# A change to a kernel

A Trainium2 kernel in raw Bass. Each change is traced through the code before it is run; then its result is given, and at the end why.

## The inputs

From the reference program:

~~~python
kernel_name = 'mk_gps_d1_gnn_r8_8b9cd9'
~~~

The reference program's inputs, by name, type and shape:

~~~text
x: float32 [6250, 512]
src: int32 [100000]
dst: int32 [100000]
L0_gnn_W_self: float32 [512, 512]
L0_gnn_W_neigh: float32 [512, 512]
L0_gnn_bias: float32 [512]
L0_gnn_gamma: float32 [512]
L0_gnn_beta: float32 [512]
L0_mix_w_qkv: float32 [1536, 512]
L0_mix_w_out: float32 [512, 512]
L0_mix_b_out: float32 [512]
L0_ffn_gate_w: float32 [8, 512]
L0_ffn_gate_b: float32 [8]
L0_ffn_sw1: float32 [2, 256, 512]
L0_ffn_sb1: float32 [2, 256]
L0_ffn_sw2: float32 [2, 512, 256]
L0_ffn_sb2: float32 [2, 512]
L0_ffn_rw1: float32 [8, 256, 512]
L0_ffn_rb1: float32 [8, 256]
L0_ffn_rw2: float32 [8, 512, 256]
L0_ffn_rb2: float32 [8, 512]
~~~

## The kernel

This version passes the check below. Parts that the changes do not touch are left out, as marked.

~~~python
from contextlib import ExitStack
import concourse.bass as bass
from concourse import mybir
ALU = mybir.AluOpType
ACT = mybir.ActivationFunctionType
AX_X = mybir.AxisListType.X
F32 = mybir.dt.float32
F16 = mybir.dt.float16
I32 = mybir.dt.int32
U32 = mybir.dt.uint32
N, D = 6250, 512
E_EDGES = 100000
T = 125
NT = N // T
G = 2
NG = NT // G
GT = G * T
KC = D // 128
SLOTS = 17
SPAN = SLOTS * 128
EPAD = E_EDGES + SPAN
EP, EC = 125, E_EDGES // 125
NE, FE = 8, 256
NS = 2
# ... lines 25 to 30 stand in the diff
SPLIT = 9
NEWTON = 3
# ... lines 33 to 36 left out
KVQ, SN, GW, W1, W2, HB, MH, KBOUND = range(8)
FFB = 4 * KC * FE
HELD = 4
OVER = NS + NE - HELD
def gps_layer_kernel(nc, x, edges, dst_flat, w_kv, w_q, w_sn, w_out, w_gate, w_1, w_2, b_1, b_2, rows, gate_b, out):
    table = nc.dram_tensor("table", [N, 2 * D], F16).ap()
    xnt = nc.dram_tensor("xnt", [NG, 128, 2 * KC * GT], F16).ap()
    x2d = nc.dram_tensor("x2d", [NG, 128, G * D], F32).ap()
# ... lines 45 to 51 stand in the diff
            return ctx.enter_context(nc.sbuf_tensor(name, shape, dt))
        names = """
            dst_in kv_in q_in sn_in wg_in ff_in0 ff_in1 small_in wout_in
            consts iota_set ident_set
            mx_done mx_turned mx_spread mx_scale w_conv_hi w_conv_lo ff_out ff_back
# ... lines 57 to 61 left out
            xt_in xg_in q_ps q_neg q_exp q_relu q_phi q_u den_ps q_den q_rec q_hat q_hi q_lo
            e_in0 e_in1 gathered_a0 gathered_a1 gathered_b0 gathered_b1 onehot0 onehot1
# ... lines 64 to 70 stand in the diff
        sem = {n: ctx.enter_context(nc.semaphore(n)) for n in names}
        def pair(name):
# ... lines 73 to 75 left out
        blocks = sb("Wff", [128, NS + NE + 1, FFB], F16)
        Wff = blocks[:, 1:NS + NE + 1]
# ... lines 78 to 84 stand in the diff
        beta_bc = sb("beta_bc", [128, D], F32)
        gateb_bc = sb("gateb_bc", [128, NE], F32)
        ident = sb("ident", [128, 128], F32)
        blk = sb("blk", [128, 128], F32)
        ones = sb("ones", [128, 1], F32)
        ones16 = sb("ones16", [128, 1], F16)
        half = sb("half", [128, 1], F32)
        tiny = sb("tiny", [128, 1], F32)
        zeros16 = sb("zeros16", [1, D], F16)
# ... lines 94 to 97 left out
        ohs = sb("ohs", [128, SLOTS * T + SLOTS * T % 2], F16)
        ohc = [sb(f"ohc{j}", [128, T], F16) for j in range(G)]
        no_nodes = ohs[:, 0:2 * NE * CAP // 128].bitcast(I32)
        after = ohs[0:T, 0:2 * 3 * 2 * NT].bitcast(F32).rearrange("p (r n) -> p r n", r=3)
        row2 = ohs[0:T, 2 * 6 * NT:2 * 6 * NT + 2 * 64].bitcast(F32).rearrange("p (r n) -> p r n", r=4)
        mx = sb("mx", [128, 24], F32)
        mg = sb("mg", [128, 8], F32)
# ... lines 105 to 118 left out
        dg = sb("dg", [T, 2, 2], F32)
# ... lines 120 to 128 left out
        chosen = sb("chosen", [T, 2, NE], F16)
        before = sb("before", [T, NE], F16)
        place = sb("place", [T, 2, NE], F32)
# ... lines 132 to 138 stand in the diff
        pos = pos_all[0:T]
        yi = [sb(f"yi{b}", [128, 4], I32) for b in range(2)]
# ... lines 141 to 144 left out
        idx = sb("idx", [128, 4], I32)
        sched2 = sb("sched2", [T, 16], I32)
        RING = SLOTS * 2 * D // 2
        region1 = sb("region1", [128, RING], F32)
        ring = [over[:, 0:2 * RING].rearrange("p (s n) -> p s n", s=SLOTS),
                region1[:, :].bitcast(F16).rearrange("p (s n) -> p s n", s=SLOTS)]
# ... lines 151 to 157 stand in the diff
            v = region[0:parts, at[0]:at[0] + words]
            at[0] += words
            assert at[0] <= region.shape[1]
            return v if dt == F32 else v.bitcast(dt)
# ... lines 162 to 174 left out
        ysb = carve(region1, 2 * D).rearrange("p (c n) -> p c n", c=2)
# ... lines 176 to 179 left out
        region2 = sb("region2", [128, 11168], F32)
# ... lines 181 to 191 left out
        d_i = first_i.bitcast(I32)
        junk = carve(region2, EC)
        n_i = junk.bitcast(I32)
        diag = carve(region2, 8, parts=8)
        largest = carve(region2, 1, parts=8)
        thr_col = carve(region2, 1)
# ... lines 198 to 203 stand in the diff
        xTg = carve(region2, 2 * KC * GT, F16).rearrange("p (s k n) -> p s k n", s=2, k=KC)
        qe = carve(region2, KC * GT).rearrange("p (k n) -> p k n", k=KC)
        hh = carve(region2, G * D)
        qr = hh[:, 0:KC * GT].rearrange("p (k n) -> p k n", k=KC)
        hh = hh[0:T, :].rearrange("p (j n) -> p j n", j=G)
        qh = carve(region2, 2 * KC * GT, F16).rearrange("p (s k n) -> p s k n", s=2, k=KC)
# ... lines 210 to 223 left out
        bank = [ctx.enter_context(nc.psum_tensor(f"bank{b}", [128, 512], F32)) for b in range(8)]
# ... lines 225 to 245 left out
        raw_sn = region2[:, 4096:8192]
        halves_sn = [slice(h * KC * D, (h + 1) * KC * D) for h in range(2)]
        wlist = [(raw_k, Wk.rearrange("p s k n -> p s (k n)"), KVQ),
# ... lines 249 to 255 stand in the diff
        edge_row = bank[2][0:1, 128:128 + NT + 2]
        def of_ff(b, h):
            lo = h * half_ff
            return Wff[:, b, lo:lo + half_ff].rearrange("p (s n) -> p s n", s=2)
        wmm = nc.tensor.matmul
# ... lines 261 to 264 left out
        def past(i):
            return not isinstance(i, int) or i > 0
        def of(eng, value):
            return value if isinstance(value, int) else eng.to_reg(value)
        block = ctx.enter_context(nc.Block())
        @block.sync
        def _(sp):
            def nodes(i):
                for j in range(G):
                    if past(i):
                        sp.wait_ge(sem["ln_out"], 2 * i + j - 1)
                    sp.dma_start(xa[j][0:T16], x[bass.ds(i * GT + j * T, T16), :]).then_inc(pair("x_in")[j], 16)
                    sp.dma_start(xa[j][T16:T], x[bass.ds(i * GT + j * T + T16, T - T16), :]).then_inc(pair("x_in")[j], 16)
# ... lines 278 to 285 left out
            sp.dma_start(raw_q, w_q).then_inc(sem["q_in"], 16)
# ... lines 287 to 293 stand in the diff
            sp.dma_start(raw_sn, w_sn).then_inc(sem["sn_in"], 16)
# ... lines 295 to 314 left out
            for n in range(OVER):
# ... lines 316 to 319 left out
                part = slice(b * FFB, (b + 1) * FFB)
# ... lines 321 to 323 left out
            def edge_steps(g, j):
# ... lines 325 to 327 left out
                lo = sp.value_load(rounds[0:1, j, bass.ds(g, 1)], min_val=0, max_val=4000)
                hi = sp.value_load(rounds[0:1, j, bass.ds(g + 1, 1)], min_val=1, max_val=4000)
                with sp.Fori(lo, hi) as r:
# ... lines 331 to 333 left out
                    off = nc.s_assert_within((first + (r - lo) * SPAN) * 2, 0, 2 * E_EDGES,
# ... lines 335 to 354 left out
                sp.dma_start(x2d[bass.ds(i, 1), :, :].rearrange("a p n -> (a p) n"), x2_all.rearrange("p j n -> p (j n)")).then_inc(sem["x2_out"], 16)
# ... lines 356 to 358 left out
                sp.dma_start(table2[bass.ds(i * G * 128, G * 128), :].rearrange("(j p) n -> p j n", j=G), tab2_all).then_inc(sem["rows2_out"], 16)
                sp.wait_ge(sem["tt_sb"], 2 * i + 2)
                sp.dma_start(x2t[bass.ds(i, 1), :, :].rearrange("a p n -> (a p) n"), tT.rearrange("p s k n -> p (s k n)")).then_inc(sem["x2t_out"], 16)
# ... lines 362 to 379 left out
            group(NG - 2, NG - 3, NG - 1, None)
# ... lines 381 to 414 stand in the diff
            def load_turned(i, b, used=True):
                if used:
                    sp.wait_ge(sem["d_f1"], 2 * i - 2)
                sp.dma_start(tTd[b].rearrange("p s k n -> p (s k n)"), x2t[bass.ds(i, 1), :, :].rearrange("a p n -> (a p) n")).then_inc(pair("dt_in")[b], 16)
            def load_x2(i, b, used=True):
                if used:
                    sp.wait_ge(sem["d_res"], 2 * i - 2)
                sp.dma_start(acc[b].rearrange("p j n -> p (j n)"), x2d[bass.ds(i, 1), :, :].rearrange("a p n -> (a p) n")).then_inc(pair("dx_in")[b], 16)
# ... lines 423 to 434 left out
        def _(pool):
            pool.memset(ident[:], 0.0).then_inc(sem["ident_set"], 1)
            pool.memset(blk[:], 0.0).then_inc(sem["ident_set"], 1)
            pool.wait_ge(sem["ident_set"], 2)
            pool.affine_select(out=ident[:], in_=ident[:], compare_op=ALU.not_equal, fill=1.0, base=0,
                               pattern=[[-1, 128]], channel_multiplier=1).then_inc(sem["ident_set"], 1)
            for h in range(2):
                pool.wait_ge(sem["ident_set"], 3 + h)
                pool.memset(blk[64 * h:64 * h + 64, 64 * h:64 * h + 64], 1.0).then_inc(sem["ident_set"], 1)
            pool.wait_ge(sem["ident_set"], 5)
            pool.iota(iota_i[:], [[1, T]], base=0, channel_multiplier=0).then_inc(sem["ident_set"], 1)
            pool.memset(tri[:], 1.0).then_inc(sem["ident_set"], 1)
# ... lines 447 to 455 stand in the diff
                    pool.dma_start(table[bass.ds(i * GT + j * T, T), :], tab[b][j]).then_inc(pair("tab_out")[j], 16)
# ... lines 457 to 488 left out
            pool.indirect_dma_start(
                out=d_i[0:NT + 1, :], out_offset=None, in_=dst_flat[0:E_EDGES].rearrange("(p c) -> p c", p=EP),
                in_offset=bass.IndirectOffsetOnAxis(ap=start_i[0:NT + 1, :].bitcast(U32), axis=0),
            ).then_inc(sem["edge_rows"], 16)
            rows_b(1, 1)
            with pool.Fori(1, (NG - 3) // 2) as m:
                for b in range(2):
# ... lines 496 to 501 stand in the diff
                lo = pool.value_load(rounds[0:1, j, bass.ds(g, 1)], min_val=0, max_val=4000)
                hi = pool.value_load(rounds[0:1, j, bass.ds(g + 1, 1)], min_val=1, max_val=4000)
                with pool.Fori(lo, hi) as r:
                    edges_in, rows_free = pool.to_reg((r + 1) * 16), pool.to_reg(r + 1)
                    pool.wait_ge(sem["consts"], 1)
                    pool.wait_ge(pair("e_in")[j], edges_in)
                    pool.wait_ge(pair("agg_half")[j], rows_free)
                    for s in range(SPLIT):
                        pool.indirect_dma_start(
                            out=ring[j][:, s, :], out_offset=None, in_=table,
                            in_offset=bass.IndirectOffsetOnAxis(ap=ebuf[j][:, 2 * s:2 * s + 1].bitcast(U32), axis=0),
                        ).then_inc(pair("gathered_a")[j], 16)
                    pool.wait_ge(sem["consts"], 1)
                    pool.wait_ge(pair("agg_ps")[j], rows_free)
                    for s in range(SPLIT, SLOTS):
                        pool.indirect_dma_start(
# ... lines 518 to 533 stand in the diff
            pool.wait_ge(sem["xt_out"], 16 * NG)
# ... lines 535 to 541 stand in the diff
            gathers(2, 1)
# ... lines 543 to 555 stand in the diff
                for c in range(2):
                    rows_free = of(pool, 2 * r - 1 + c)
                    pool.wait_ge(sem["consts"], 1)
                    if past(r):
                        pool.wait_ge(sem["ct_ps"], rows_free)
                    pool.indirect_dma_start(
                        out=tg[:, c, :], out_offset=None, in_=table2,
                        in_offset=bass.IndirectOffsetOnAxis(ap=idx[:, 2 * turn + c:2 * turn + c + 1].bitcast(U32), axis=0),
                    ).then_inc(sem["g_in"], 16)
            pool.wait_ge(sem["sched2_set"], 1)
            total = pool.value_load(sched2[0:1, NE:NE + 1], min_val=2 * NE, max_val=400)
            pool.wait_ge(sem["ix_in"], 16)
# ... lines 568 to 573 left out
                    pool.wait_ge(sem["consts"], 1)
                    pool.wait_ge(sem["ix_in"], list_in)
# ... lines 576 to 578 left out
            pool.wait_ge(sem["consts"], 1)
            pool.wait_ge(sem["y_st"], all_out)
            last_in = pool.to_reg((total + 1) // 2 * 64 + 32)
            pool.wait_ge(sem["consts"], 1)
            pool.wait_ge(sem["g_in"], last_in)
            pool.wait_ge(sem["x2_out"], 16 * NG)
            pool.wait_ge(sem["x2t_out"], 16 * NG)
            for k in range(NS):
                pool.dma_start(sb2[:, k, :], b_2[NE + k:NE + k + 1, :].partition_broadcast(T)).then_inc(sem["b2_in"], 16)
            def chosen_rows(i, b, used=True):
# ... lines 589 to 593 left out
                pool.wait_ge(sem["consts"], 1)
                pool.wait_ge(sem["yi_set"], slots_in)
                for j in range(G):
                    for k in range(2):
                        pool.indirect_dma_start(
                            out=yr[b][:, j, k, :], out_offset=None, in_=yd,
                            in_offset=bass.IndirectOffsetOnAxis(ap=yi[b][:, 2 * j + k:2 * j + k + 1].bitcast(U32), axis=0),
                        ).then_inc(pair("yg_in")[b], 16)
            pool.wait_ge(sem["pos_set"], 2)
# ... lines 603 to 609 left out
        def _(act):
# ... lines 611 to 678 left out
            act.wait_ge(sem["disp_set"], 1)
            act.dma_start(yd[MINS * CH:MAXS * CH, :].rearrange("(p r) (h n) -> p (r h) n", p=128, h=2),
                          no_nodes.bitcast(F32)[:, None, 0:D // 2].broadcast_to([128, (MAXS - MINS) * CH // 128 * 2, D // 2])).then_inc(sem["yd_zero"], 16)
# ... lines 682 to 695 left out
                        act.wait_ge(sem["rows2_out"], 16 * i)
# ... lines 697 to 703 left out
                        act.wait_ge(sem["x2t_out"], 16 * i)
                    act.activation(tT[:, :, :, both(j)], parts16(j, T), ACT.Copy).then_inc(sem["tt_sb"], 1)
            def gate(i):
                act.wait_ge(sem["gate_dve"], GATE_STEPS * i + 6)
                if past(i):
                    act.wait_ge(sem["gate_dve"], GATE_STEPS * (i - 1) + 11)
# ... lines 710 to 752 left out
            act.wait_ge(sem["agg_end"], NT)
            act.wait_ge(sem["sched2_set"], 1)
# ... lines 755 to 759 left out
            def step(e, r):
# ... lines 761 to 769 left out
                if past(r):
                    act.wait_ge(sem["cp_ps"], 2 * r + 1)
                act.activation(hTc[:, 0], gelc, ACT.Copy, scale=sg[:, HB:HB + 1]).then_inc(sem["c_hi"], 1)
            def store_rows(n):
# ... lines 774 to 780 stand in the diff
                hi = act.value_load(sched2[0:1, e + 1:e + 2], min_val=2 * e + 2, max_val=400)
                step(e, lo)
                if e:
                    store_rows(lo)
                with act.Fori(lo + 1, hi) as r:
# ... lines 786 to 808 left out
            act.wait_ge(sem["x2_out"], 16 * NG)
            act.wait_ge(sem["rows2_out"], 16 * NG)
            act.wait_ge(sem["x2t_out"], 16 * NG)
# ... lines 812 to 819 left out
        def _(pe):
            pe.wait_ge(sem["consts"], 8)
            pe.wait_ge(sem["ident_set"], 6)
            pe.wait_ge(sem["disp_set"], 4)
# ... lines 824 to 834 left out
            def turn(i, b):
# ... lines 836 to 917 left out
            for p in range(KC):
                last = wmm(bank[1][:, p:p + 1], kacc[:, 128 * p:128 * p + 128], ones[0:T, :], start=True, stop=True, skip_group_check=True)
# ... lines 920 to 922 left out
            for p in range(KC):
                c = slice(128 * p, 128 * p + 128)
# ... lines 925 to 945 stand in the diff
                            pe.wait_ge(pair("gathered_b")[j], (r + 1) * (16 * (SLOTS - SPLIT)))
                        for part in range(2):
                            last = wmm(bank[6][0:T, :], oh[j][:, s, :], ring[j][:, s, part * D:(part + 1) * D],
                                       start=False, stop=False, skip_group_check=True)
                            if s == SPLIT and part == 0:
                                last.then_inc(pair("ring_in")[j], 1)
                        if s == SPLIT - 1:
                            last.then_inc(pair("agg_half")[j], 1)
                    last.then_inc(pair("agg_ps")[j], 1)
                wmm(bank[6][0:T, 0:1], zeros16[0:1, 0:T], zeros16[0:1, 0:1], start=False, stop=True, skip_group_check=True).then_inc(sem["agg_end"], 1)
# ... lines 956 to 973 left out
                pe.wait_ge(sem["gate_dve"], GATE_STEPS * i + 9)
# ... lines 975 to 981 left out
            def group(i, prev, nxt):
# ... lines 983 to 995 left out
                    pe.wait_ge(sem["gate_dve"], GATE_STEPS * (prev - 1) + 12)
# ... lines 997 to 1001 left out
                for j in range(G):
# ... lines 1003 to 1013 left out
                    if j == 0:
                        if prev is not None:
                            turn_normalised(prev)
                            pe.wait_ge(sem["tt_sb"], 2 * prev + 2)
                        for c in range(2):
                            pe.wait_ge(sem["q_u"], 4 * i + 2 * c + 2)
                            for k in range(2):
# ... lines 1021 to 1027 stand in the diff
                pe.wait_ge(sem["mh_done"], 1)
                pe.wait_ge(sem["q_hi"], 2 * i + 2)
# ... lines 1030 to 1049 left out
                group(i, i - 1, i + 1)
            group(NG - 1, NG - 2, None)
# ... lines 1052 to 1060 stand in the diff
                pe.nop().then_inc(sem["rows_landed"], 1)
                if past(r):
                    pe.wait_ge(sem["ct_act"], r)
                    pe.wait_ge(sem["ct_dve"], r)
                for c in range(2):
                    for part in range(2):
# ... lines 1067 to 1082 left out
            def project(e, n):
                pe.wait_ge(sem["c_hi"], n)
                pe.wait_ge(sem["c_lo"], n)
                for j in range(2):
                    pe.wait_ge(sem["y_sb"], 2 * n + j)
                    for c in range(2):
                        m = slice(128 * j, 128 * j + 128)
# ... lines 1090 to 1092 left out
            turn_rows(0)
            for e in range(NE):
# ... lines 1095 to 1101 stand in the diff
                    project(e - 1, lo)
                with pe.Fori(lo + 1, hi) as r:
# ... lines 1104 to 1155 left out
        def _(dve):
            tt, ts, stt = dve.tensor_tensor, dve.tensor_scalar, dve.scalar_tensor_tensor
            for t, v in ((ones, 1.0), (ones16, 1.0), (half, -0.5), (tiny, 1e-8), (zeros16, 0.0), (ones16w, 1.0), (mx, 0.0), (before, 0.0)):
                dve.memset(t[:], v).then_inc(sem["consts"], 1)
            dve.memset(no_nodes, 0).then_inc(sem["disp_set"], 1)
            dve.memset(pos_all[:], 0).then_inc(sem["pos_set"], 1)
            dve.wait_ge(sem["pos_set"], 1)
            for n, loaded in enumerate(("kv_in", "q_in")):
                dve.wait_ge(sem[loaded], 16)
                dve.tensor_reduce(mx[:, n:n + 1], wlist[n][0], AX_X, ALU.max, apply_absolute_value=True).then_inc(sem["mx_done"], 1)
            dve.wait_ge(sem["mx_done"], 2)
            dve.tensor_reduce(mg[:, KVQ:KVQ + 1], mx[:, 0:2], AX_X, ALU.max).then_inc(sem["mx_done"], 1)
            dve.wait_ge(sem["ident_set"], 6)
            dve.tensor_copy(iota_f[:], iota_i[:]).then_inc(sem["iota_set"], 1)
            dve.wait_ge(sem["iota_set"], 1)
            dve.tensor_copy(iota_e[:], iota_f[:, 0:NE]).then_inc(sem["iota_set"], 1)
            dve.wait_ge(sem["iota_set"], 2)
            ts(eoff[:], iota_e[:], float(CAP), None, ALU.mult).then_inc(sem["disp_set"], 1)
            dve.wait_ge(sem["ident_set"], 9)
            dve.tensor_copy(ident16[:], ident[:]).then_inc(sem["disp_set"], 1)
            dve.tensor_copy(tri16[:], tri[:]).then_inc(sem["disp_set"], 1)
# ... lines 1177 to 1183 stand in the diff
                dve.tensor_reduce(largest[0:cols, :], bank[b][0:cols, 0:128], AX_X, ALU.max).then_inc(sem["mx_done"], 1)
                dve.wait_ge(sem["mx_done"], (4, 20, 21)[n - 1])
                ts(diag[0:cols, 0:cols], ident[0:cols, 0:cols], largest[0:cols, :], None, ALU.mult).then_inc(sem["mx_spread"], 1)
# ... lines 1187 to 1190 left out
            def scales(cols, sm, n):
                ts(ma[:, cols], ma[:, cols], 2.0 ** -40, None, ALU.max).then_inc(sm, 1)
                dve.wait_ge(sm, n + 1)
                ts(mp[:, cols].bitcast(I32), ma[:, cols].bitcast(I32), 0x7F800000, None, ALU.bitwise_and).then_inc(sm, 1)
                dve.wait_ge(sm, n + 2)
                ts(sg[:, cols].bitcast(I32), mp[:, cols].bitcast(I32), -1.0, float((127 + 14 + 127) << 23), ALU.mult, ALU.add).then_inc(sm, 1)
# ... lines 1197 to 1205 left out
                    dve.wait_ge(sem["consts"], 1)
# ... lines 1207 to 1211 left out
            def normal(i, src, ready, done, f):
                base = NORM_STEPS * i
# ... lines 1214 to 1218 left out
                    dve.wait_ge(sem["consts"], 1)
# ... lines 1220 to 1259 left out
            def rows_b(i):
# ... lines 1261 to 1267 left out
                if i == MAX_AT:
                    dve.wait_ge(sem["mx_done"], 17)
                    for grp in (W1, W2):
                        dve.tensor_reduce(mg[:, grp:grp + 1], of_halves[:, grp - W1, :], AX_X, ALU.max).then_inc(sem["mx_done"], 1)
                if i == CONV0 + 4:
                    dve.wait_ge(sem["wout_in"], 32)
                    tt(beta_bc[0:T, :], beta_bc[0:T, :], Mf[0:T, 0, :], ALU.add).then_inc(sem["beta_set"], 1)
# ... lines 1275 to 1278 left out
                    low_ff(i - 1 - CONV0, 1)
                if i == 1:
# ... lines 1281 to 1287 stand in the diff
                    edge_count()
                    dve.wait_ge(sem["ff_in0"], 32 * first_ff)
                if ABS0 <= i < ABS0 + NS + NE:
# ... lines 1291 to 1293 left out
                    dve.tensor_reduce(of_halves[:, :, b], raw_ff[b], AX_X, ALU.max, apply_absolute_value=True).then_inc(sem["mx_done"], 1)
# ... lines 1295 to 1326 left out
                dve.wait_ge(sem["iota_set"], 4)
# ... lines 1328 to 1404 left out
            def onehots(g, j):
                t = 2 * g + j
                made_in = pair("onehot")[j]
                lo = dve.value_load(rounds[0:1, j, bass.ds(g, 1)], min_val=0, max_val=4000)
                hi = dve.value_load(rounds[0:1, j, bass.ds(g + 1, 1)], min_val=1, max_val=4000)
                value = of(dve, 4 + t)
                dve.wait_ge(sem["consts"], 1)
                dve.wait_ge(sem["iota_set"], value)
                with dve.Fori(lo, hi) as r:
                    dve.wait_ge(pair("e_in")[j], (r + 1) * 16)
                    dve.wait_ge(pair("agg_ps")[j], r + 1)
                    tt(oh[j], iota_f[:, None, :].broadcast_to([128, SLOTS, T]),
                       ebuf[j][:, 1:2 * SLOTS:2][:, :, None].broadcast_to([128, SLOTS, T]), ALU.is_equal).then_inc(made_in, 1)
                    dve.wait_ge(made_in, 6 * r + 1)
                    with nc.allow_low_precision("counts of at most 17 are whole numbers in float16"):
                        tt(halves, oh[j][:, 0:8, :], oh[j][:, 8:16, :], ALU.add).then_inc(made_in, 1)
                        for n, left in enumerate((4, 2, 1)):
                            made = of(dve, 6 * r + 2 + n)
                            dve.wait_ge(sem["consts"], 1)
                            dve.wait_ge(made_in, made)
                            tt(halves[:, 0:left, :], halves[:, 0:left, :], halves[:, left:2 * left, :], ALU.add).then_inc(made_in, 1)
                        made = of(dve, 6 * r + 5)
                        dve.wait_ge(sem["consts"], 1)
                        dve.wait_ge(made_in, made)
                        tt(ohc[j][:], halves[:, 0, :], oh[j][:, SLOTS - 1, :], ALU.add).then_inc(made_in, 1)
# ... lines 1430 to 1439 stand in the diff
            dve.wait_ge(sem["ctx_ps"], 2 * NG + 1)
            dve.wait_ge(sem["beta_set"], 1)
            for b in range(2, KC):
                ts(Mf[:, b, :], bank[4 + b][:, :], sv[:, S_CX:S_CX + 1], None, ALU.mult).then_inc(sem["cx_sb"], 1)
            dve.wait_ge(sem["ksum_ps"], 1)
            ts(ksum[:], bank[1][:, 0:KC], 1e-30, None, ALU.max).then_inc(sem["ksum_sb"], 1)
            dve.wait_ge(sem["ksum_sb"], 1)
# ... lines 1447 to 1456 stand in the diff
               ALU.mult).then_inc(sem["ctx_sb"], 1)
            for p in range(KC):
                dve.wait_ge(sem["m_ps"], p + 1)
                ts(Mf[:, p, :], bank[2 + p][:, :], kinv[:, p:p + 1], None, ALU.mult).then_inc(sem["mf_set"], 1)
            dve.wait_ge(sem["mf_set"], KC)
            dve.tensor_reduce(mg[:, MH:MH + 1], Mf.rearrange("p k n -> p (k n)"), AX_X, ALU.max,
                              apply_absolute_value=True).then_inc(sem["mf_max"], 1)
# ... lines 1464 to 1468 left out
            scales(slice(MH, MH + 1), sem["mh_scale"], 0)
# ... lines 1470 to 1474 left out
            dve.memset(x2_all[96:128], 0.0).then_inc(sem["x2_pad"], 1)
            dve.memset(tab2_all[96:128], 0.0).then_inc(sem["x2_pad"], 1)
            dve.wait_ge(sem["x2_pad"], 2)
# ... lines 1478 to 1481 left out
            def gate(i):
                done, base = sem["gate_dve"], GATE_STEPS * i
# ... lines 1484 to 1487 left out
                dve.wait_ge(sem["consts"], 1)
# ... lines 1489 to 1492 left out
                dve.wait_ge(sem["consts"], 1)
# ... lines 1494 to 1502 left out
                dve.wait_ge(done, base + 8)
                tt(chosen[:], choice[:, :, 0, :], choice[:, :, 1, :], ALU.add).then_inc(done, 1)
                dve.wait_ge(sem["gate_exp"], 4 * i + 4)
                dve.reciprocal(gs[:, :, 2:3], gs[:, :, 1:2]).then_inc(done, 1)
                dve.wait_ge(done, base + 10)
                tt(wk[:, bass.ds(2 * i, 2), :], ew[:], gs[:, :, 2:3].broadcast_to([T, G, 2]), ALU.mult).then_inc(done, 1)
            def places(i):
                done, base = sem["gate_dve"], GATE_STEPS * i
                dve.wait_ge(sem["pos_ps"], i + 1)
                tt(place[:], bank[3][0:T, 0:16].rearrange("p (j e) -> p j e", j=G),
                   eoff[0:T, None, :].broadcast_to([T, G, NE]), ALU.add).then_inc(done, 1)
                dve.wait_ge(done, base + 12)
                tt(placed[:], choice[:], place[:, :, None, :].broadcast_to([T, G, 2, NE]), ALU.mult).then_inc(done, 1)
# ... lines 1516 to 1530 stand in the diff
                    dve.wait_ge(sem["q_ps"], 2 * i + c + 1)
                    if past(i):
                        dve.wait_ge(sem["q_lo"], 2 * i)
                        dve.wait_ge(sem["q_hi"], 2 * i)
                    ts(qe[:, cc, :], two(4 + c), sv[:, S_Q:S_Q + 1], 0.0, ALU.mult, ALU.min).then_inc(sem["q_neg"], 1)
                for j in range(G):
                    dve.wait_ge(sem["mt_hi"], 2 * i + j + 1)
                    tt(mT[:, 1, :, both(j)], four(2 + j), mT[:, 0, :, both(j)], ALU.subtract).then_inc(sem["mt_lo"], 1)
                for c in range(2):
# ... lines 1540 to 1542 left out
                    tt(qe[:, cc, :], qe[:, cc, :], qr[:, cc, :], ALU.add).then_inc(sem["q_phi"], 1)
# ... lines 1544 to 1579 left out
                        dve.wait_ge(sem["x2_out"], 16 * i)
# ... lines 1581 to 1602 left out
            stepped = sem["cnt_step"]
            dve.wait_ge(sem["agg_end"], NT)
            dve.wait_ge(sem["cnt_ps"], 1)
# ... lines 1606 to 1610 left out
            dve.wait_ge(sem["gate_dve"], GATE_STEPS * NG)
# ... lines 1612 to 1617 left out
            for e in range(1, NE):
                dve.wait_ge(stepped, n)
                ts(P1, P0, float(e * CAP), SH[:, e - 1:e], ALU.is_ge, ALU.mult).then_inc(stepped, 1)
                dve.wait_ge(stepped, n + 1)
                tt(P2, P2, P1, ALU.add).then_inc(stepped, 1)
                n += 2
            a, b, d = KA, KB, 1
            while d < NE + 1:
                dve.wait_ge(stepped, n)
                dve.tensor_copy(b[:, 0:d], a[:, 0:d]).then_inc(stepped, 1)
                tt(b[:, d:NE + 1], a[:, d:NE + 1], a[:, 0:NE + 1 - d], ALU.add).then_inc(stepped, 1)
                a, b, d, n = b, a, 2 * d, n + 2
# ... lines 1630 to 1635 stand in the diff
            def turned_rows(r):
                dve.wait_ge(sem["ct_ps"], 2 * r + 2)
                if past(r):
                    dve.wait_ge(sem["ch_ps"], r)
                dve.tensor_copy(tTc[:, :, :, 128:256], parts16(3, 128)).then_inc(sem["ct_dve"], 1)
            def made(e, n):
                for j in range(2):
                    dve.wait_ge(sem["cp_ps"], 2 * n + j)
                    dve.wait_ge(sem["y_st"], n * 16)
                    stt(ysb[:, j, :], bank[4 + j][:, :], sv[:, S_W2:S_W2 + 1], b2bc[:, e, :], ALU.mult, ALU.add).then_inc(sem["y_sb"], 1)
# ... lines 1646 to 1649 left out
            for e in range(NE):
                lo = dve.value_load(sched2[0:1, e:e + 1], min_val=2 * e, max_val=400) if e else 0
# ... lines 1652 to 1664 left out
            def combine(i, b):
# ... lines 1666 to 1673 left out
                for k in range(2):
                    for j in range(G):
                        if k:
                            dve.wait_ge(sem["d_y"], 4 * i + j + 1)
                        stt(x2b[:, j, :], yr[b][0:T, j, k, :], wcur[b][:, 2 * j + k:2 * j + k + 1], x2b[:, j, :], ALU.mult, ALU.add).then_inc(sem["d_y"], 1)
                for j in range(G):
# ... lines 1680 to 1683 left out
                    stt(res[b][0:T, j, :], bank[2 + 2 * b + j][0:T, :], sv[0:T, S_W2:S_W2 + 1], x2b[:, j, :], ALU.mult, ALU.add).then_inc(sem["d_res"], 1)
            combine(0, 0)
            combine(1, 1)
            with dve.Fori(1, NG // 2) as m:
# ... lines 1688 to 1694 stand in the diff
    import concourse.bacc as bacc
    from concourse.bass_utils import run_bass_kernel_spmd
# ... lines 1697 to 1729 left out
~~~

## The check

Each version is built for the chip and then run in the instruction-level simulator with its race detector on. The run must end, and the outputs must be finite and agree with the reference within bounds. A version can fail by a data race, a semaphore race, a deadlock, NaN or inf, wrong values, a read of memory that it has not written, or a refusal by the build. The simulator fills memory that was never written with NaN and refuses most reads of bytes that still belong to an earlier tile.

## Change 1, to the kernel above

~~~diff
--- before.py
+++ after.py
@@ -25,6 +25,7 @@
 FC = (NS + NE) * FE // 128
 CH = 256
 CAP = -(-N // CH) * CH
+COLS = NE * CAP // 128
 MINS = -(-2 * N // CH)
 MAXS = 2 * N // CH + 2 * NE
 T16 = T // 16 * 16
@@ -45,7 +46,6 @@
     table2 = nc.dram_tensor("table2", [NT * 128, 2 * D], F16).ap()
     x2t = nc.dram_tensor("x2t", [NG, 128, 2 * KC * GT], F16).ap()
     ffd = nc.dram_tensor("ffd", [128, OVER * FFB], F16).ap()
-    slots = nc.dram_tensor("slots", [NE * CAP, 1], I32).ap()
     yd = nc.dram_tensor("yd", [MAXS * CH, D], F32).ap()
     with ExitStack() as ctx:
         def sb(name, shape, dt):
@@ -64,7 +64,7 @@
             deg_step ring_in0 ring_in1 agg_half0 agg_half1 agg_ps0 agg_ps1 agg_end mean_sb
             mt_ps mt_hi mt_lo h_ps h_sb h_step h_gam h_res att_ps x2_sb z_step
             tn_sb tn_hi tn_lo tt_ps tt_sb gate_ps gate_dve gate_exp pos_ps
-            rows2_out x2t_out x2_out scat slots_out yd_zero disp_set pos_set x2_pad cnt_ps cnt_step sched2_set
+            rows2_out x2t_out x2_out slot_oh slot_ps idx_set yd_zero disp_set pos_set x2_pad cnt_ps cnt_step sched2_set
             b2_in ix_in g_in ix_taken rows_landed ct_ps ct_act ct_dve ch_ps c_gelu c_hi c_lo cp_ps y_sb y_st
             sb2_sum dt_in0 dt_in1 dx_in0 dx_in1 yi_set yg_in0 yg_in1 d_f1 d_gelu d_hi d_lo d_f2 d_y d_res d_out0 d_out1
         """.split()
@@ -78,7 +78,6 @@
         Mh = blocks[:, 0].rearrange("p (s k n) -> p s k n", s=2, k=KC)
         over = Wff[:, HELD:].rearrange("p b n -> p (b n)")
         Wg = sb("Wg", [128, 2, KC, NE], F16)
-        wgf = sb("wgf", [128, KC * NE], F32)
         b1 = sb("b1", [128, FC], F32)
         bias_bc = sb("bias_bc", [128, D], F32)
         gamma_bc = sb("gamma_bc", [128, D], F32)
@@ -132,7 +131,12 @@
         placed = sb("placed", [T, 2, 2, NE], F32)
         posf = sb("posf", [T, 2, 2], F32)
         posi = sb("posi", [T, 2, 2], I32)
-        tok = sb("tok", [T, 2], I32)
+        posc = sb("posc", [T, 2, 2], F32)
+        posr = sb("posr", [T, 2, 2], F32)
+        tok = sb("tok", [128, 2], I32)
+        own = sb("own", [128, 1], F32)
+        tile_row = sb("tile_row", [128, 2], F32)
+        counted = sb("counted", [T, 1], F32)
         eoff = sb("eoff", [128, NE], F32)
         wk = sb("wk", [T, NT, 2], F32)
         pos_all = sb("pos_all", [128, NT, 2], I32)
@@ -151,7 +155,14 @@
         oh = [held[:, 0:SLOTS * T].rearrange("p (s n) -> p s n", s=SLOTS)
               for held in (over[:, 2 * RING:2 * RING + SLOTS * T + SLOTS * T % 2], ohs)]
         halves = over[:, OVER * FFB - SLOTS // 2 * T:].rearrange("p (s n) -> p s n", s=SLOTS // 2)
-        assert 2 * RING + SLOTS * T <= (OVER - 1) * FFB <= OVER * FFB - SLOTS // 2 * T
+        spare = 2 * RING + SLOTS * T + SLOTS * T % 2
+        iota_c = over[0:T, spare:spare + COLS]
+        slot_c = over[0:T, spare + COLS:spare + 5 * COLS].rearrange("p (j k n) -> p j k n", j=G, k=2)
+        slot_p = over[0:T, spare + 5 * COLS:spare + 5 * COLS + 8 * 128].rearrange("p (j k v n) -> p j k v n", j=G, k=2, v=2)
+        assert spare + 5 * COLS + 8 * 128 <= OVER * FFB - SLOTS // 2 * T
+        idx_all = ohs[:, 1200:1200 + 2 * COLS].bitcast(I32)
+        iota_n = ohs[:, 0:2 * COLS].bitcast(I32)
+        assert 2 * 6 * NT + 2 * 4 * 64 <= 1200 and 1200 + 2 * COLS <= SLOTS * T
         at = [0]
         def carve(region, n, dt=F32, parts=128):
             words = n if dt == F32 else n // 2
@@ -198,6 +209,7 @@
         start_row = carve(region2, 2)
         start_i = carve(region2, 1).bitcast(I32)
         start_n = carve(region2, 1)
+        wgf = carve(region2, KC * NE)
         all_ones = tri[0:8, :]
         at[0] = 0
         xg = carve(region2, G * D, parts=T).rearrange("p (j n) -> p j n", j=G)
@@ -249,7 +261,7 @@
                  (raw_q, Wq[:].rearrange("p s k n -> p s (k n)"), KVQ),
                  (raw_sn[:, halves_sn[0]], Wsn[:].rearrange("p s k n -> p s (k n)")[:, :, halves_sn[0]], SN),
                  (raw_sn[:, halves_sn[1]], Wsn[:].rearrange("p s k n -> p s (k n)")[:, :, halves_sn[1]], SN),
-                 (wgf[:], Wg[:].rearrange("p s k n -> p s (k n)"), GW)]
+                 (wgf, Wg[:].rearrange("p s k n -> p s (k n)"), GW)]
         NW = len(wlist)
         ABS0, MAX_AT, SN_AT, CONV0 = 2, 12, 13, 14
         edge_col = bank[2][0:NT + 1, 128:129]
@@ -287,7 +299,7 @@
             nodes(0)
             sp.dma_start(d_i[0:EP, :], dst_flat[0:E_EDGES].rearrange("(p c) -> p c", p=EP)).then_inc(sem["dst_in"], 16)
             sp.dma_start(n_i[0:EP, :], dst_flat[1:E_EDGES + 1].rearrange("(p c) -> p c", p=EP)).then_inc(sem["dst_in"], 16)
-            sp.dma_start(wgf[:], w_gate).then_inc(sem["wg_in"], 16)
+            sp.dma_start(wgf, w_gate).then_inc(sem["wg_in"], 16)
             for b in range(2):
                 load_ff(b)
             nodes(1)
@@ -381,34 +393,40 @@
             store_normalised(NG - 2)
             for b in range(OVER):
                 sp.wait_ge(sem["agg_end"], NT if b == OVER - 1 else NT - 1)
+                if b == OVER - 2:
+                    break
                 part = slice(b * FFB, (b + 1) * FFB)
                 sp.dma_start(over[:, part], ffd[:, part]).then_inc(sem["ff_back"], 16)
             store_x2(NG - 1)
             store_normalised(NG - 1)
             sp.wait_ge(sem["agg_end"], NT)
+            sp.wait_ge(sem["slot_ps"], NG)
+            part = slice((OVER - 2) * FFB, OVER * FFB)
+            sp.dma_start(over[:, part], ffd[:, part]).then_inc(sem["ff_back"], 16)
+            sp.wait_ge(sem["agg_end"], NT)
             sp.wait_ge(sem["sched2_set"], 1)
-            sp.wait_ge(sem["scat"], 64 * NG)
+            sp.wait_ge(sem["idx_set"], 1)
             for e in range(NE):
                 lo = sp.value_load(sched2[0:1, e:e + 1], min_val=2 * e, max_val=400) if e else 0
                 hi = sp.value_load(sched2[0:1, e + 1:e + 2], min_val=2 * e + 2, max_val=400)
                 if e == 0:
-                    sp.dma_start(idx[:, 0:2], slots[0:CH, :].rearrange("(p c) o -> p (c o)", p=128)).then_inc(sem["ix_in"], 16)
+                    sp.dma_start(idx[:, 0:2], idx_all[:, 0:2]).then_inc(sem["ix_in"], 16)
                 with sp.Fori(lo if e else 1, hi) as r:
                     taken, landed = sp.to_reg(r), sp.to_reg(r + 1)
                     sp.wait_ge(sem["sched2_set"], 1)
                     sp.wait_ge(sem["ix_taken"], taken)
                     sp.wait_ge(sem["rows_landed"], landed)
-                    off = nc.s_assert_within((r - lo) * CH + e * CAP, e * CAP, (e + 1) * CAP - CH,
+                    off = nc.s_assert_within((r - lo) * 2 + e * (CAP // 128), e * (CAP // 128), (e + 1) * (CAP // 128) - 2,
                                               skip_runtime_bounds_check_because="an expert has tokens / CH steps, rounded up")
                     turn = nc.s_assert_within((r & 1) * 2, 0, 2, skip_runtime_bounds_check_because="r & 1 is 0 or 1")
-                    sp.dma_start(idx[:, bass.ds(turn, 2)], slots[bass.ds(off, CH), :].rearrange("(p c) o -> p (c o)", p=128)).then_inc(sem["ix_in"], 16)
+                    sp.dma_start(idx[:, bass.ds(turn, 2)], idx_all[:, bass.ds(off, 2)]).then_inc(sem["ix_in"], 16)
             for n in range(2):
                 taken, landed = sp.to_reg(hi + n), sp.to_reg(hi + n + 1)
                 sp.wait_ge(sem["sched2_set"], 1)
                 sp.wait_ge(sem["ix_taken"], taken)
                 sp.wait_ge(sem["rows_landed"], landed)
                 turn = nc.s_assert_within((hi + n & 1) * 2, 0, 2, skip_runtime_bounds_check_because="r & 1 is 0 or 1")
-                sp.dma_start(idx[:, bass.ds(turn, 2)], slots[0:CH, :].rearrange("(p c) o -> p (c o)", p=128)).then_inc(sem["ix_in"], 16)
+                sp.dma_start(idx[:, bass.ds(turn, 2)], idx_all[:, 0:2]).then_inc(sem["ix_in"], 16)
             sp.wait_ge(sem["x2_out"], 16 * NG)
             sp.wait_ge(sem["rows2_out"], 16 * NG)
             sp.wait_ge(sem["x2t_out"], 16 * NG)
@@ -447,9 +465,7 @@
             pool.wait_ge(sem["ident_set"], 7)
             pool.affine_select(out=tri[:], in_=tri[:], compare_op=ALU.is_ge, fill=0.0, base=-1,
                                pattern=[[1, 128]], channel_multiplier=-1).then_inc(sem["ident_set"], 1)
-            pool.iota(tok[:], [[128, 2]], base=-G * 128, channel_multiplier=1).then_inc(sem["ident_set"], 1)
-            pool.wait_ge(sem["disp_set"], 1)
-            pool.dma_start(slots.rearrange("(p c) o -> p (c o)", p=128), no_nodes).then_inc(sem["slots_out"], 16)
+            pool.iota(tok[:], [[128, 2]], base=0, channel_multiplier=1).then_inc(sem["ident_set"], 1)
             def tabs(i, b):
                 for j in range(G):
                     pool.wait_ge(sem["xn_lo"], 2 * i + j + 1)
@@ -496,6 +512,8 @@
                     rows_b(2 * m + b, b)
             rows_b(NG - 3, 0)
             rows_b(NG - 2, 1, False)
+            pool.wait_ge(sem["yd_zero"], 16)
+            pool.iota(iota_n, [[1, COLS]], base=0, channel_multiplier=0).then_inc(sem["ident_set"], 1)
             for j in range(G):
                 pool.wait_ge(pair("tab_out")[j], 16 * NG)
             def gathers(g, j):
@@ -518,16 +536,6 @@
                             out=ring[j][:, s, :], out_offset=None, in_=table,
                             in_offset=bass.IndirectOffsetOnAxis(ap=ebuf[j][:, 2 * s:2 * s + 1].bitcast(U32), axis=0),
                         ).then_inc(pair("gathered_b")[j], 16)
-            def dispatch(i):
-                placed_in = of(pool, GATE_STEPS * i + 17)
-                pool.wait_ge(sem["consts"], 1)
-                pool.wait_ge(sem["gate_dve"], placed_in)
-                for j in range(G):
-                    for k in range(2):
-                        pool.indirect_dma_start(
-                            out=slots, out_offset=bass.IndirectOffsetOnAxis(ap=posi[:, j, k:k + 1].bitcast(U32), axis=0),
-                            in_=tok[:, j:j + 1], in_offset=None,
-                        ).then_inc(sem["scat"], 16)
             pool.wait_ge(sem["sched_set"], 1)
             pool.wait_ge(sem["ff_out"], 16 * OVER)
             gathers(0, 0)
@@ -535,7 +543,6 @@
             pool.wait_ge(sem["ctx_ps"], 2 * NG + 1)
             pool.wait_ge(sem["ksum_ps"], 1)
             gathers(0, 1)
-            pool.wait_ge(sem["slots_out"], 16)
             gathers(1, 0)
             gathers(1, 1)
             gathers(2, 0)
@@ -543,13 +550,9 @@
             with pool.Fori(2, NG - 1) as i:
                 gathers(i + 1, 0)
                 gathers(i + 1, 1)
-                dispatch(i - 2)
-            dispatch(NG - 3)
             pool.wait_ge(sem["agg_end"], NT)
             for e in range(NE):
                 pool.dma_start(b2bc[:, e, :], b_2[e:e + 1, :].partition_broadcast(128)).then_inc(sem["b2_in"], 16)
-            dispatch(NG - 2)
-            dispatch(NG - 1)
             pool.wait_ge(sem["agg_end"], NT)
             pool.wait_ge(sem["rows2_out"], 16 * NG)
             def rows_of(r, turn):
@@ -774,7 +777,7 @@
                 act.wait_ge(sem["y_sb"], 2 * n + 3)
                 off = nc.s_assert_within((n - 1) * CH, 0, (MAXS - 1) * CH,
                                           skip_runtime_bounds_check_because="there are no more than MAXS steps")
-                act.dma_start(yd[bass.ds(off, CH), :].rearrange("(p c) n -> p c n", p=128), ysb).then_inc(sem["y_st"], 16)
+                act.dma_start(yd[bass.ds(off, CH), :].rearrange("(c p) n -> p c n", p=128), ysb).then_inc(sem["y_st"], 16)
             turned_rows(0)
             for e in range(NE):
                 lo = act.value_load(sched2[0:1, e:e + 1], min_val=2 * e, max_val=400) if e else 0
@@ -925,21 +928,30 @@
                 for k in range(KC):
                     last = wmm(bank[0][:, c], Wv[:, k, c], Mf[:, k, c], start=(k == 0), stop=(k == KC - 1), skip_group_check=True)
             last.then_inc(sem["cs_ps"], 1)
+            wmm(bank[7][:, :], zeros16[0:1, 0:128], zeros16[0:1, :], start=True, stop=False, skip_group_check=True)
             pe.wait_ge(sem["ctx_sb"], 1)
             pe.wait_ge(sem["wout_in"], 32)
             for p in range(KC):
                 wmm(bank[2 + p][:, :], ctxT[:, p, :], WoutT[:, p, :], start=True, stop=True).then_inc(sem["m_ps"], 1)
-            def aggregate(g, j):
+            def slot_list(i):
+                pe.wait_ge(sem["slot_oh"], 12 * i + 12)
+                for j in range(G):
+                    for k in range(2):
+                        for v in range(2):
+                            last = wmm(bank[7][:, 0:COLS], slot_p[:, j, k, v, :], slot_c[:, j, k, :], start=False, stop=False, skip_group_check=True)
+                last.then_inc(sem["slot_ps"], 1)
+            def aggregate(g, j, listed=None):
                 t = 2 * g + j
                 lo = pe.value_load(rounds[0:1, j, bass.ds(g, 1)], min_val=0, max_val=4000)
                 hi = pe.value_load(rounds[0:1, j, bass.ds(g + 1, 1)], min_val=1, max_val=4000)
                 if past(t):
                     pe.wait_ge(sem["mean_sb"], t)
                 wmm(bank[6][0:T, :], zeros16[0:1, 0:T], zeros16[0:1, :], start=True, stop=False, skip_group_check=True)
-                wmm(bank[7][0:T, 0:1], zeros16[0:1, 0:T], zeros16[0:1, 0:1], start=True, stop=False, skip_group_check=True)
+                if listed is not None:
+                    slot_list(listed)
                 with pe.Fori(lo, hi) as r:
                     pe.wait_ge(pair("onehot")[j], 6 * r + 6)
-                    wmm(bank[7][0:T, 0:1], ohc[j][:], ones16[:], start=False, stop=False, skip_group_check=True)
+                    wmm(bank[7][0:T, COLS:COLS + 1], ohc[j][:], ones16[:], start=False, stop=False, skip_group_check=True)
                     pe.wait_ge(pair("gathered_a")[j], (r + 1) * (16 * SPLIT))
                     for s in range(SLOTS):
                         if s == SPLIT:
@@ -1021,7 +1033,9 @@
                                 last = wmm(two(c)[:, k, :], blk[:], qe[:, 2 * c + k, :], start=True, stop=True)
                             last.then_inc(sem["den_ps"], 1)
                         if nxt is not None:
-                            aggregate(nxt, 0)
+                            aggregate(nxt, 0, prev - 1 if prev is not None and past(prev) else None)
+                        else:
+                            slot_list(prev - 1)
                         if prev is not None:
                             pe.wait_ge(sem["mt_lo"], 2 * i + 2)
                             gate(prev)
@@ -1052,9 +1066,11 @@
             turn_normalised(NG - 1)
             pe.wait_ge(sem["gate_dve"], GATE_STEPS * (NG - 2) + 12)
             gate(NG - 1)
+            slot_list(NG - 2)
             places(NG - 1)
             pe.wait_ge(sem["gate_dve"], GATE_STEPS * NG)
             wmm(bank[2][0:T, 0:NE], ones16w[0:T, 0:T], before[:], start=True, stop=True).then_inc(sem["cnt_ps"], 1)
+            slot_list(NG - 1)
             pe.wait_ge(sem["sched2_set"], 1)
             def turn_rows(r):
                 pe.wait_ge(sem["g_in"], (r + 1) * 32)
@@ -1095,7 +1111,7 @@
                 lo = pe.value_load(sched2[0:1, e:e + 1], min_val=2 * e, max_val=400) if e else 0
                 hi = pe.value_load(sched2[0:1, e + 1:e + 2], min_val=2 * e + 2, max_val=400)
                 if e == HELD:
-                    pe.wait_ge(sem["ff_back"], 16 * OVER)
+                    pe.wait_ge(sem["ff_back"], 16 * (OVER - 1))
                 hidden(e, lo)
                 turn_rows(lo + 1)
                 if e:
@@ -1177,7 +1193,7 @@
             dve.wait_ge(sem["disp_set"], 4)
             dve.memset(all_ones, 1.0).then_inc(sem["disp_set"], 1)
             ts(thr[:, 0:NT + 1], iota_f[:, 0:NT + 1], float(T), None, ALU.mult).then_inc(sem["iota_set"], 1)
-            ts(thr_col[0:T, :], tok[:, 0:1], float(G * 128), float(T), ALU.add, ALU.mult).then_inc(sem["iota_set"], 1)
+            ts(thr_col[:, :], tok[:, 0:1], float(T), None, ALU.mult).then_inc(sem["iota_set"], 1)
             def spread(n):
                 dve.wait_ge(sem["mx_turned"], 2 * n - 1)
                 b, c0, cols = ((2, KVQ, 1), (2, SN, 5), (1, MH, 1))[n - 1]
@@ -1281,7 +1297,7 @@
                     dve.wait_ge(sem["sn_in"], 32)
                     dve.tensor_reduce(mg[:, SN:SN + 1], raw_sn, AX_X, ALU.max, apply_absolute_value=True).then_inc(sem["mx_done"], 1)
                     dve.wait_ge(sem["wg_in"], 16)
-                    dve.tensor_reduce(mg[:, GW:GW + 1], wgf[:], AX_X, ALU.max, apply_absolute_value=True).then_inc(sem["mx_done"], 1)
+                    dve.tensor_reduce(mg[:, GW:GW + 1], wgf, AX_X, ALU.max, apply_absolute_value=True).then_inc(sem["mx_done"], 1)
                     dve.wait_ge(sem["small_in"], 80)
                     dve.tensor_reduce(mg[:, HB:HB + 1], b1[:], AX_X, ALU.max, apply_absolute_value=True).then_inc(sem["mx_done"], 1)
                 if i == ABS0:
@@ -1430,10 +1446,11 @@
                 ts(iota_f[:], iota_f[:], float(T), None, ALU.add).then_inc(sem["iota_set"], 1)
             def means(g, j):
                 dve.wait_ge(sem["agg_end"], 2 * g + j + 1)
-                ts(dg[:, j, 0:1], bank[7][0:T, 0:1], 1.0, None, ALU.max).then_inc(sem["deg_step"], 1)
-                dve.wait_ge(sem["deg_step"], 4 * g + 2 * j + 1)
+                stt(dg[:, j, 0:1], bank[7][0:T, COLS:COLS + 1], counted[:], ones[0:T, :], ALU.subtract, ALU.max).then_inc(sem["deg_step"], 1)
+                dve.wait_ge(sem["deg_step"], 6 * g + 3 * j + 1)
                 dve.reciprocal(dg[:, j, 1:2], dg[:, j, 0:1]).then_inc(sem["deg_step"], 1)
-                dve.wait_ge(sem["deg_step"], 4 * g + 2 * j + 2)
+                dve.tensor_copy(counted[:], bank[7][0:T, COLS:COLS + 1]).then_inc(sem["deg_step"], 1)
+                dve.wait_ge(sem["deg_step"], 6 * g + 3 * j + 3)
                 if past(g):
                     dve.wait_ge(sem["mt_ps"], 2 * g)
                 ts(mean[:, j, :], bank[6][0:T, :], dg[:, j, 1:2], None, ALU.mult).then_inc(sem["mean_sb"], 1)
@@ -1447,10 +1464,16 @@
             dve.reciprocal(kinv[:], ksum[:]).then_inc(sem["ksum_sb"], 1)
             dve.wait_ge(sem["ksum_sb"], 2)
             dve.wait_ge(sem["disp_set"], 5)
-            dve.wait_ge(sem["slots_out"], 16)
             dve.wait_ge(sem["yd_zero"], 16)
             dve.wait_ge(sem["ff_out"], 16 * OVER)
             dve.wait_ge(sem["sched_set"], 1)
+            dve.tensor_copy(own[:], tok[:, 0:1]).then_inc(sem["disp_set"], 1)
+            dve.memset(counted[:], 0.0).then_inc(sem["disp_set"], 1)
+            dve.memset(tile_row[:, 0:1], 0.0).then_inc(sem["disp_set"], 1)
+            dve.memset(tile_row[:, 1:2], 128.0).then_inc(sem["disp_set"], 1)
+            dve.wait_ge(sem["ident_set"], 10)
+            dve.tensor_copy(iota_c, iota_n[0:T, :]).then_inc(sem["disp_set"], 1)
+            dve.wait_ge(sem["disp_set"], 10)
             onehots(0, 0)
             dve.wait_ge(sem["cs_ps"], 1)
             tt(ctxT, bank[0][:, :].rearrange("p (k n) -> p k n", k=KC), blk[:, None, :].broadcast_to([128, KC, 128]),
@@ -1516,15 +1539,24 @@
                 dve.wait_ge(done, base + 13)
                 dve.tensor_reduce(posf[:], placed[:], AX_X, ALU.add).then_inc(done, 1)
                 dve.wait_ge(done, base + 14)
+                ts(posi[:], posf[:], 1.0 / 128, -0.5 + 1.0 / 256, ALU.mult, ALU.add).then_inc(done, 1)
+                dve.tensor_copy(pos[:, bass.ds(2 * i, 2), :], posf[:]).then_inc(done, 1)
+                tt(before[:], before[:], chosen[:, 0, :], ALU.add).then_inc(done, 1)
+                dve.wait_ge(done, base + 17)
+                dve.tensor_copy(posc[:], posi[:]).then_inc(done, 1)
+                tt(before[:], before[:], chosen[:, 1, :], ALU.add).then_inc(done, 1)
+                dve.wait_ge(done, base + 18)
+                stt(posr[:], posc[:], -128.0, posf[:], ALU.mult, ALU.add).then_inc(done, 1)
+                dve.wait_ge(done, base + 20)
                 if past(i):
-                    dve.wait_ge(sem["scat"], 64 * i)
-                dve.tensor_copy(posi[:], posf[:]).then_inc(done, 1)
-                dve.tensor_copy(pos[:, bass.ds(2 * i, 2), :], posf[:]).then_inc(done, 1)
-                ts(tok[:], tok[:], G * 128, None, ALU.add).then_inc(done, 1)
-                tt(before[:], before[:], chosen[:, 0, :], ALU.add).then_inc(done, 1)
-                dve.wait_ge(done, base + 18)
-                tt(before[:], before[:], chosen[:, 1, :], ALU.add).then_inc(done, 1)
-                assert GATE_STEPS == 19
+                    dve.wait_ge(sem["slot_ps"], i)
+                for j in range(G):
+                    for k in range(2):
+                        ts(slot_c[:, j, k, :], iota_c, posc[:, j, k:k + 1], None, ALU.is_equal).then_inc(sem["slot_oh"], 1)
+                        ts(slot_p[:, j, k, 0, :], iota_c[:, 0:128], posr[:, j, k:k + 1], own[0:T, :], ALU.is_equal, ALU.mult).then_inc(sem["slot_oh"], 1)
+                        ts(slot_p[:, j, k, 1, :], iota_c[:, 0:128], posr[:, j, k:k + 1], tile_row[0:T, j:j + 1], ALU.is_equal, ALU.mult).then_inc(sem["slot_oh"], 1)
+                ts(tile_row[:], tile_row[:], G * 128.0, None, ALU.add).then_inc(done, 1)
+                assert GATE_STEPS == 21
             def group(i, prev, nxt):
                 for c in range(2):
                     cc = slice(2 * c, 2 * c + 2)
@@ -1630,6 +1662,8 @@
             dve.wait_ge(stepped, n)
             dve.tensor_copy(pos[:].rearrange("p t k -> p (t k)"), P2).then_inc(sem["pos_set"], 1)
             dve.tensor_copy(sched2[:, 0:NE + 1], a[:, 0:NE + 1]).then_inc(sem["sched2_set"], 1)
+            dve.wait_ge(sem["slot_ps"], NG)
+            dve.tensor_copy(idx_all, bank[7][:, 0:COLS]).then_inc(sem["idx_set"], 1)
             dve.wait_ge(sem["agg_end"], NT)
             dve.wait_ge(sem["b2_in"], 16 * NE)
             dve.wait_ge(sem["sched2_set"], 1)
@@ -1688,7 +1722,7 @@
                 for b in range(2):
                     combine(2 * m + b, b)
             combine(NG - 1, 0)
-GATE_STEPS = 19
+GATE_STEPS = 21
 NORM_STEPS = 6 + 3 * NEWTON
 def kernel(**inputs):
     import numpy as np
~~~

### Trace

1. Hunks in order.
- `COLS = NE * CAP // 128`: CAP = 6400, COLS = 400.
- DRAM `slots` removed; semaphores `scat`, `slots_out` replaced by `slot_oh`, `slot_ps`, `idx_set`.
- `wgf` moves from its own tensor into `region2`.
- New `posc`, `posr`, `own`, `tile_row`, `counted`; `tok` grows to 128 partitions.
- New views `iota_c`, `slot_c`, `slot_p` in `over`; `idx_all`, `iota_n` in `ohs`.
- SP: reload of `over` split; `idx` loaded from `idx_all`.
- Pool: `tok` base 0, `iota_n` iota, `dispatch` removed.
- ACT: `yd` layout `(c p)`.
- PE: `bank[7]` zeroed once, `slot_list`, degree column moved to COLS, `ff_back` count.
- DVE: `thr_col`, `means` with `counted`, setup writes, new tail of `places`, `idx_all` copy; GATE_STEPS 21.

2. Layout in `over` (fp16 elements). FFB = 4096, OVER = 6, total 24576. 2·RING = 17408, spare = 17408 + 2125 + 1 = 19534. `iota_c` 19534..19934, `slot_c` ..21534, `slot_p` ..22558, `halves` from 23576. The assert holds. Block 4 is 16384..20480, block 5 is 20480..24576. In `ohs`: 700 ≤ 1200 and 2000 ≤ 2125; byte offset 2400 is aligned for int32. New SBUF is a few dozen bytes, with `wgf` freeing 128; `region2`'s total cannot be formed.

3. Reload of `over`. b = 0..3 each wait `agg_end` NT−1 and load; b = 4 breaks. Blocks 0..3 end at 16384, inside `ring[0]`, last read by tile 48, whose `agg_end` count is 49. Blocks 4 and 5 load after `slot_ps` NG, which follows PE's last read of `slot_p`, itself after the last reads of `iota_c` counted by `slot_oh`. Five DMAs give 80 = `16 * (OVER - 1)`. Counts agree.

4. `iota_n` over `no_nodes`, `after`, `row2`. Pool waits `yd_zero` 16, so the DMA read of `no_nodes` is over. `after` and `row2` share elements 0..700; some of their readers are left out. DVE reads `iota_n` behind `ident_set` 10 (previously 9 increments, this iota the tenth). `onehots(0, 1)` rewrites `ohs` after `disp_set` 10 = 5 + 5.

5. `own` and `thr_col`. `tok[p, 0]` was p − 256 with 256 added; now it is p. Same product p·T. `thr_col` was carved with 128 partitions, matching `tok`.

6. `wgf` in `region2`. It lies in the first carving, loaded under `wg_in`; its position relative to `raw_sn` at 4096..8192 depends on lines left out.

7. Gate counts. Base + 14 stands after the reduce. Then `posi` 15, `pos` 16, `before` 17, wait 17, `posc` 18, `before` 19, wait 18, `posr` 20, wait 20, `tile_row` 21. Total 21, matching the constant; PE's `GATE_STEPS * NG` follows the last. `slot_oh` gains 12 per group, matching `12 * i + 12`.

8. `posi` value. posf = 128c + r gives c + r/128 − 0.5 + 1/256, within c ± 0.4961. Round to nearest gives c. Truncation gives c − 1 for r < 64 with c ≥ 1; `posr` would then exceed 127, the token would be dropped and values would be wrong. The Trainium skill does not say how this output cast rounds. Open, and at most a wrong value seen at the end.

9. Slot values. `slot_p` v = 0 carries p ≤ 124; v = 1 carries 128·t ≤ 6272, which is 49·2^7, exact in fp16. The fp32 sum is the `table2` row 128t + p. Empty slots keep 0, as `no_nodes` gave. Slot s sits at partition s % 128, column s // 128, so step rows are c·128 + p, matching `(c p)`. Matmul shapes: K = 125, M = 128, N = 400, fp16 both sides.

10. `tile_row` update against its readers. The last instruction in the loop is `ts(slot_p[:, j, k, 1, :], ..., tile_row[0:T, j:j + 1], ...)`, incrementing `slot_oh`. Directly after comes `ts(tile_row[:], tile_row[:], G * 128.0, None, ALU.add)`. No `wait_ge(sem["slot_oh"], ...)` stands between them. The earlier wait, `done` base + 20, precedes the readers. Is this write ordered after four pointer-scalar reads on the same engine? The Trainium skill, "VectorE: DVE Perf Modes", says a DVE instruction that is not held can start before earlier ones finish; its measured stale cases are read-after-write, not this write-after-read. The removed `tok` update sat behind `wait_ge(sem["scat"], 64 * i)`, which ordered it after the scatter's reads. The new update has no semaphore after its readers, on every trip from i = 0. The pair stands unordered by any printed line.

11. `counted`. The `stt` reads it (count 1), the wait on 6g + 3j + 1 follows, then the copy writes it; the wait on + 3 covers the next read. For g = 0, j = 1: waits 4 and 6. Closed by those waits.

12. `bank[7]` between PE and DVE. `means` reads column 400 behind `agg_end`. The next `aggregate` waits `mean_sb` t, which follows `deg_step` + 3, before `slot_list(listed)`. The standalone calls differ. `slot_list(prev - 1)` in `group(NG - 1)` sits at j == 0, outside that wait; tiles 48 and 49 were aggregated in group 23. The Trainium skill, "PSUM — Partial Sum Buffer", says different columns of one bank and quadrant still collide. Whether an earlier PE wait in group 24 covers `means(24, 1)` is in lines left out; in the j == 0 branch PE waits `mt_lo` 2i + 2 only after this call. Possible conflict, late in the run.

13. Zeroing `bank[7]`. The `start=True` matmul follows the `cs_ps` matmuls with no new wait. DVE reads `bank[4 + b]` for b = 2, 3, so `bank[7]`, incrementing `cx_sb`. Before, the first write to `bank[7]` after that read came in `aggregate`, after `pe.wait_ge(sem["ctx_sb"], 1)`. Now it precedes that wait. The `bank[0]` matmuls read `Mf[:, k, c]` for k up to 3, and `Mf[:, 3]` is the output of that `bank[7]` read, so PE must already have waited on `cx_sb`; the wait line is left out, but the passing data flow demands it. Closed through `Mf`.

14. Deadlock. PE `slot_list(i)` needs `places(i)` on DVE, which needs `pos_ps` i + 1 and `slot_ps` i. In group i PE lists i − 2; `places(i − 2)` was issued on PE earlier. With prev = 1 it lists 0; with prev = 0 `past` is false. Group 24 lists 22, then 23 and 24 follow: 25 = NG. `slot_list(23)` precedes PE's `places(24)`, so DVE's wait on `slot_ps` 24 is met. Whether prev is the int 0 in group 1 lies in omitted lines.

15. `idx_all`. The copy waits `slot_ps` NG; `agg_end` NT came earlier, so `oh[1]` reads are done. SP waits `idx_set`. The slot group never issues a `stop=True`; the PSUM page allows a synchronised read in mid-group.

16. Weighing. Counts, layouts and reload order hold. The unguarded `tile_row` write of step 10 occurs on every schedule, first in `places(0)`, ahead of the possible `bank[7]` conflict of step 12 and the rounding question of step 8. Its weakness is that it is a same-engine write after read. Together with step 12, the forecast is a data race.

Verdict before the run: it fails with a data race (chance of passing: 40 in 100).

### Result

The version failed with a data race.

~~~text
RaceCondition: Single-core race (core 0)
WRITE(tile_row) without proper synchronization with prior op READ(tile_row) which is DVE instruction #698, but this WRITE is only synchronized with DVE instructions through #692.
Prior Instruction I-10228 : DVE TensorScalarPtr out=[dt.float16@Wff_set+42398:[[45056, 125], [1, 128]]] in=[dt.float16@Wff_set+40014:[[45056, 125], [1, 128]], dt.float32@posr_set+1:[[4, 125], [1, 1]], dt.float32@tile_row_set:[[2, 125], [1, 1]]] op0=AluOpType.is_equal reverse0=False op1=AluOpType.mult reverse1=False apply_transpose=False is_tensor_scalar_addr=False is_scalar_tensor_tensor=False is_tensor_tensor_scan=False negate_second_output=False  update:S[slot_oh]++1
Current Instruction I-10235 : DVE TensorScalarPtr out=[dt.float32@tile_row_set:[[2, 128], [1, 2]]] in=[dt.float32@tile_row_set:[[2, 128], [1, 2]], 256] op0=AluOpType.add reverse0=False op1=AluOpType.bypass reverse1=False apply_transpose=False is_tensor_scalar_addr=False is_scalar_tensor_tensor=False is_tensor_tensor_scan=False negate_second_output=False  update:S[gate_dve]++1
~~~

## Trying a fix

Step 10 found it. The current instruction's +256 is the `tile_row` update; I-10228, `posr_set+1`, is the v = 1 reader for j = 0, k = 1, sixth after `posr`, hence #698 against #692. A wait for all twelve `slot_oh` counts must precede the update.

~~~diff
--- before.py
+++ after.py
@@ -1556,4 +1556,5 @@
                         ts(slot_p[:, j, k, 0, :], iota_c[:, 0:128], posr[:, j, k:k + 1], own[0:T, :], ALU.is_equal, ALU.mult).then_inc(sem["slot_oh"], 1)
                         ts(slot_p[:, j, k, 1, :], iota_c[:, 0:128], posr[:, j, k:k + 1], tile_row[0:T, j:j + 1], ALU.is_equal, ALU.mult).then_inc(sem["slot_oh"], 1)
+                dve.wait_ge(sem["slot_oh"], 12 * i + 12)
                 ts(tile_row[:], tile_row[:], G * 128.0, None, ALU.add).then_inc(done, 1)
                 assert GATE_STEPS == 21
~~~

Each group adds twelve to `slot_oh`, all before the new wait, so it can be met and orders every reader before the update. It also orders the next group's `posc` and `posr` writes after their readers. No increment count or space changes. What remains is what the first fault may hide: the `bank[7]` pair of step 12, likely covered by a left-out wait, and the rounding of `posi` in step 8. Passing is more likely than not. Chance of passing: 73 in 100.

The patched version passed the check.

The run confirms that `dve.wait_ge(sem["slot_oh"], 12 * i + 12)` closes the reported race; the patched version was not run on a chip. It cures the fault, with no more order than needed: the twelfth count is itself a read of `tile_row`. The forecast's "likely covered by a left-out wait" for `bank[7]` stays a guess, though nothing failed there.

## Why change 1 failed

The deciding rule comes from the message: program order on DVE does not order a write after a read without a wait or an explicit drain. Before the change, `wait_ge(sem["scat"], 64 * i)` stood between the scatter's reads of `tok` and its update. The Trainium skill, "VectorE: DVE Perf Modes", measures stale same-engine read after write only, so harm on a chip is not settled.

The trace in hindsight. Step 10 decided it, with the right pair and cause. Two numbers elsewhere are false: in step 2 the left side of the first `ohs` assert is 600 + 512 = 1112, not 700, and in step 4 `after` and `row2` reach element 728, not 700. Both stay below 1200, so the layout conclusion holds.

The patched version leaves the `posi` cast and the standalone `slot_list` calls unchanged and passes. The truncation doubt of step 8 and the `bank[7]` conflict of step 12 therefore do not show in the simulator; the chip is not run. Steps 4, 6, 12, 13 and 14 rested partly on left-out lines; step 13 inferred the `cx_sb` wait from data flow.

To carry over. When a change adds a write to a tile that earlier instructions read, even on the same engine, look for a wait before the write that can be met only after those reads have completed, or, for compute reads on the same engine, for an explicit drain after those reads. A wait placed before the readers does not cover them.
